# Reordering of the input-load, residual-load, max-row and stack transfers in the sync engine's per-step DMA program

A Trainium2 kernel in raw Bass, reviewed for correctness before it was run.

## The reference

~~~python
import numpy as np
import jax
import jax.numpy as jnp
def _softmax(x, axis=-1):
    return jax.nn.softmax(x, axis=axis)
def _gelu(x):
    return jax.nn.gelu(x, approximate=True)
def _silu(x):
    return jax.nn.silu(x)
def _sigmoid(x):
    return jax.nn.sigmoid(x)
def _layernorm(x, axis=-1, eps=1e-05):
    m = jnp.mean(x, axis=axis, keepdims=True)
    v = jnp.var(x, axis=axis, keepdims=True)
    return (x - m) / jnp.sqrt(v + eps)
def _scatter_add(tgt, idx, src, axis=0):
    return tgt.at[idx].add(src)
def _segment_sum(src, seg, n):
    return jax.ops.segment_sum(src, seg, n)
kernel_name = 'mk_seq_preln_d1_jaxref_r4_785af5'
def setup_inputs(seed: int=0):
    np.random.seed(seed)
    _w = jnp.asarray
    def _L0_attn_setup():
        import jax, jax.numpy as jnp
        import numpy as np
        SEQLEN, K, OLDK, HEADS = (512, 256, 256, 16)
        BASE = 10000.0
        def rope(x):
            t = x.shape[1]
            half = K // 2
            theta = 1.0 / BASE ** (jnp.arange(half, dtype=jnp.float32) / half)
            ang = jnp.arange(t, dtype=jnp.float32)[:, None] * theta[None, :]
            cos, sin = (jnp.cos(ang), jnp.sin(ang))
            xr = x.reshape(x.shape[0], t, half, 2)
            xe, xo = (xr[..., 0], xr[..., 1])
            re = xe * cos - xo * sin
            im = xe * sin + xo * cos
            return jnp.stack([re, im], axis=-1).reshape(x.shape)
        key = jax.random.key(seed)
        ks = jax.random.split(key, 5)
        b = 4
        x = jax.random.normal(ks[0], (b, SEQLEN, OLDK), jnp.float32)
        sc_in = 1.0 / np.sqrt(OLDK).astype(np.float32)
        Wq = jax.random.normal(ks[1], (K, OLDK), jnp.float32) * sc_in
        Wk = jax.random.normal(ks[2], (K, OLDK), jnp.float32) * sc_in
        Wv = jax.random.normal(ks[3], (K, OLDK), jnp.float32) * sc_in
        Wu = jax.random.normal(ks[4], (K, K), jnp.float32) * (1.0 / np.sqrt(K).astype(np.float32))
        bu = jnp.zeros((K,), jnp.float32)
        return {'x': x, 'Wq': Wq, 'Wk': Wk, 'Wv': Wv, 'Wu': Wu, 'bu': bu}
    _L0_attn_in = _L0_attn_setup()
    def _L0_ffn_setup():
        import jax, jax.numpy as jnp
        import numpy as np
        DIM = 256
        def _reference_tuple_inner(x, W_r, W_k, W_v, mu_r, mu_k):
            B, T, C = x.shape
            x_prev = jnp.concatenate([jnp.zeros((B, 1, C), x.dtype), x[:, :-1, :]], axis=1)
            xr = mu_r * x + (1.0 - mu_r) * x_prev
            xk = mu_k * x + (1.0 - mu_k) * x_prev
            r = jax.nn.sigmoid(jnp.einsum('btc,dc->btd', xr, W_r))
            k = jnp.einsum('btc,dc->btd', xk, W_k)
            k_act = jnp.square(jax.nn.relu(k))
            out = r * jnp.einsum('btc,dc->btd', k_act, W_v)
            new_state = x[:, -1, :]
            return (out, new_state)
        key = jax.random.key(seed)
        ks = jax.random.split(key, 6)
        B, T, C = (8, 512, DIM)
        x = jax.random.normal(ks[0], (B, T, C), dtype=jnp.float32)
        s = 1.0 / np.sqrt(C)
        W_r = jax.random.uniform(ks[1], (C, C), jnp.float32, -s, s)
        W_k = jax.random.uniform(ks[2], (C, C), jnp.float32, -s, s)
        W_v = jax.random.uniform(ks[3], (C, C), jnp.float32, -s, s)
        mu_r = jax.random.uniform(ks[4], (C,), jnp.float32)
        mu_k = jax.random.uniform(ks[5], (C,), jnp.float32)
        return {'x': x, 'W_r': W_r, 'W_k': W_k, 'W_v': W_v, 'mu_r': mu_r, 'mu_k': mu_k}
    _L0_ffn_in = _L0_ffn_setup()
    _d = {'L0_attn_x': _L0_attn_in['x'], 'L0_attn_Wq': _L0_attn_in['Wq'], 'L0_attn_Wk': _L0_attn_in['Wk'], 'L0_attn_Wv': _L0_attn_in['Wv'], 'L0_attn_Wu': _L0_attn_in['Wu'], 'L0_attn_bu': _L0_attn_in['bu'], 'L0_ffn_W_r': _L0_ffn_in['W_r'], 'L0_ffn_W_k': _L0_ffn_in['W_k'], 'L0_ffn_W_v': _L0_ffn_in['W_v'], 'L0_ffn_mu_r': _L0_ffn_in['mu_r'], 'L0_ffn_mu_k': _L0_ffn_in['mu_k']}
    _x0 = _d['L0_attn_x']
    _d['L0_attn_x'] = jax.random.normal(jax.random.fold_in(jax.random.key(seed), 1), (32, 512, 256), dtype=_x0.dtype)
    del _x0
    return _d
def reference(L0_attn_x, L0_attn_Wq, L0_attn_Wk, L0_attn_Wv, L0_attn_Wu, L0_attn_bu, L0_ffn_W_r, L0_ffn_W_k, L0_ffn_W_v, L0_ffn_mu_r, L0_ffn_mu_k):
    def _L0_attn_ref(x, Wq, Wk, Wv, Wu, bu):
        import jax, jax.numpy as jnp
        import numpy as np
        SEQLEN, K, OLDK, HEADS = (512, 256, 256, 16)
        BASE = 10000.0
        def rope(x):
            t = x.shape[1]
            half = K // 2
            theta = 1.0 / BASE ** (jnp.arange(half, dtype=jnp.float32) / half)
            ang = jnp.arange(t, dtype=jnp.float32)[:, None] * theta[None, :]
            cos, sin = (jnp.cos(ang), jnp.sin(ang))
            xr = x.reshape(x.shape[0], t, half, 2)
            xe, xo = (xr[..., 0], xr[..., 1])
            re = xe * cos - xo * sin
            im = xe * sin + xo * cos
            return jnp.stack([re, im], axis=-1).reshape(x.shape)
        b, t, _ = x.shape
        h = HEADS
        s = K // h
        q = rope(x @ Wq.T)
        k = rope(x @ Wk.T)
        v = x @ Wv.T
        q = q.reshape(b, t, h, s).transpose(0, 2, 1, 3)
        k = k.reshape(b, t, h, s).transpose(0, 2, 1, 3)
        v = v.reshape(b, t, h, s).transpose(0, 2, 1, 3)
        dot = jnp.einsum('bhqd,bhkd->bhqk', q, k) / jnp.sqrt(jnp.float32(s))
        att = jax.nn.softmax(dot, axis=-1)
        out = jnp.einsum('bhqk,bhkd->bhqd', att, v)
        out = out.transpose(0, 2, 1, 3).reshape(b, t, h * s)
        return out @ Wu.T + bu
    def _L0_ffn_ref(x, W_r, W_k, W_v, mu_r, mu_k):
        import jax, jax.numpy as jnp
        import numpy as np
        DIM = 256
        def _reference_tuple_inner(x, W_r, W_k, W_v, mu_r, mu_k):
            B, T, C = x.shape
            x_prev = jnp.concatenate([jnp.zeros((B, 1, C), x.dtype), x[:, :-1, :]], axis=1)
            xr = mu_r * x + (1.0 - mu_r) * x_prev
            xk = mu_k * x + (1.0 - mu_k) * x_prev
            r = jax.nn.sigmoid(jnp.einsum('btc,dc->btd', xr, W_r))
            k = jnp.einsum('btc,dc->btd', xk, W_k)
            k_act = jnp.square(jax.nn.relu(k))
            out = r * jnp.einsum('btc,dc->btd', k_act, W_v)
            new_state = x[:, -1, :]
            return (out, new_state)
        return _reference_tuple_inner(x, W_r, W_k, W_v, mu_r, mu_k)[0]
    x = L0_attn_x
    x = x + _L0_attn_ref(_layernorm(x, axis=-1), L0_attn_Wq, L0_attn_Wk, L0_attn_Wv, L0_attn_Wu, L0_attn_bu)
    x = x + _L0_ffn_ref(_layernorm(x, axis=-1), L0_ffn_W_r, L0_ffn_W_k, L0_ffn_W_v, L0_ffn_mu_r, L0_ffn_mu_k)
    return x
_drawn_inputs = setup_inputs
def setup_inputs(seed=0):
    import zlib
    import numpy as np
    out = dict(_drawn_inputs(seed))
    spreads = {'L0_attn_bu': (0.0, 0.1)}
    factors = {'L0_ffn_W_r': 3.16, 'L0_ffn_mu_r': 6.411}
    for name, (base, spread) in spreads.items():
        noise = np.random.default_rng([zlib.crc32(name.encode()), seed]).standard_normal(out[name].shape)
        drawn = base * np.exp(spread * noise) if base else spread * noise
        out[name] = jnp.asarray(drawn.astype(out[name].dtype))
    for name, factor in factors.items():
        out[name] = (out[name] * factor).astype(out[name].dtype)
    return out
~~~

## The kernel before

This version passed the check below.

Parts that the change does not touch are left out, as marked.

~~~python
from contextlib import ExitStack
import concourse.bass as bass
from concourse import mybir
ALU = mybir.AluOpType
ACT = mybir.ActivationFunctionType
AX = mybir.AxisListType
F32 = mybir.dt.float32
F32R = mybir.dt.float32r
BF16 = mybir.dt.bfloat16
P = 128
B, T, C = 32, 512, 256
H, D = 16, 16
HALF = D // 2
CB = C // P
TC = T // P
GH = 4
NG = H // GH
UNITS = NG * TC
SCORES = UNITS * GH
LEAD = 7
COPIES = 3
SROWS = COPIES * D
MROWS = 2
PAIRS = H // 2
VW = D + 1
SLOTS = 2
EPS = 1e-5
FIRST, LAST = -3, B + 1
LOOP_FROM, LOOP_PAIRS = 2, 13
CONSTS = 7
LOOP_TO = LOOP_FROM + 2 * LOOP_PAIRS
# ... lines 32 to 47 left out
def layer_kernel(nc, x, wq, wk, wv, wu, bu, w_r, w_k, w_v, mu_r, mu_k, cos_t, sin_t, out):
    scratch = nc.dram_tensor("parts_scratch", [2, 2, 2 * D, H * T], F32)
    with ExitStack() as ctx:
        def sb(name, shape, dt=F32):
            return ctx.enter_context(nc.sbuf_tensor(name, shape, dt))
        def sem(name):
            return ctx.enter_context(nc.semaphore(name))
        ident = sb("ident", [P, P])
        WEIGHTS = ("q", "k", "v", "u", "r", "fk", "fv")
# ... lines 57 to 80 left out
        mparts = sb("mparts", [GH * TC, MROWS, P], F32R)
        inv = sb("inv", [P, T // 32])
        attn = sb("attn", [P, T])
        attnT = sb("attnT", [P, CB, T])
        y = [sb(f"y{n}", [P, TC, C]) for n in range(2)]
        yn = sb("yn", [P, TC, C])
        ynT = sb("ynT", [P, CB, T + 1])
        sums = ynT[:, 0, 1:T + 1]
        stats2 = sb("stats2", [P, TC, 6])
        mv2 = sb("mv2", [P, TC, 2])
        rs2 = sb("rs2", [P, TC])
        nm2 = sb("nm2", [P, TC])
        ve2 = sb("ve2", [P, TC])
        mean2 = sb("mean2", [P, TC])
        mixT = yn[:, :, :].rearrange("p (o c) d -> p o (c d)", o=CB)
        xrT = sb("xrT", [P, CB, T])
        r_hi = sb("r_hi", [P, CB, T], F32R)
        r_lo = sb("r_lo", [P, CB, T], F32R)
        f_hi = sb("f_hi", [P, CB, T], F32R)
        f_lo = sb("f_lo", [P, CB, T], F32R)
        gate = sb("gate", [P, TC, C])
        st_ps = ctx.enter_context(nc.psum_tensor("st_ps", [P, 2, T], F32))
        s_ps = ctx.enter_context(nc.psum_tensor("s_ps", [P, 2, T], F32))
        pv_ps = ctx.enter_context(nc.psum_tensor("pv_ps", [P, 2, T], F32))
        d_ps = ctx.enter_context(nc.psum_tensor("d_ps", [P, 2, T], F32))
        w_qk_in, w_in, c_in, ident_ok, const_ok = sem("w_qk_in"), sem("w_in"), sem("c_in"), sem("ident_ok"), sem("const_ok")
        wT_ready, w_hi_done, wT_done = sem("wT_ready"), sem("w_hi_done"), sem("wT_done")
        x_in, xres_in, parts_out, stack_in = sem("x_in"), sem("xres_in"), sem("parts_out"), sem("stack_in")
        mrow_in, attn_in, out_stored = sem("mrow_in"), sem("attn_in"), sem("out_stored")
        st_ready, s_ready, pv_done = sem("st_ready"), sem("s_ready"), sem("pv_done")
        xT_ready, qk_ready, v_ready = sem("xT_ready"), sem("qk_ready"), sem("v_ready")
        mt_ready, wu_ready, yT_ready = sem("mt_ready"), sem("wu_ready"), sem("yT_ready")
        k_ready, r_ready, o_ready = sem("k_ready"), sem("r_ready"), sem("o_ready")
        exp_done, xn_done, xnT_done = sem("exp_done"), sem("xn_done"), sem("xnT_done")
        v_done, hi_done = sem("v_done"), sem("hi_done")
        yn_done, ynT_done = sem("yn_done"), sem("ynT_done")
        xnT_split = sem("xnT_split")
        r_hi_done, r_lo_done = sem("r_hi_done"), sem("r_lo_done")
        f_hi_done, f_lo_done = sem("f_hi_done"), sem("f_lo_done")
        a_hi_done, a_lo_done = sem("a_hi_done"), sem("a_lo_done")
        relu_done, tanh_done = sem("relu_done"), sem("tanh_done")
        max_done, msplit = sem("max_done"), sem("msplit")
        ln1_stat, ln2_stat = sem("ln1_stat"), sem("ln2_stat")
        ln1_scale, ln2_scale = sem("ln1_scale"), sem("ln2_scale")
        norm_step, attn_done = sem("norm_step"), sem("attn_done")
        res_done, gated = sem("res_done"), sem("gated")
        qk_done, rope_step = sem("qk_done"), sem("rope_step")
        sub2 = sem("sub2")
        bu_added, diff_done, shift_done = sem("bu_added"), sem("diff_done"), sem("shift_done")
        ksq_done, out_done = sem("ksq_done"), sem("out_done")
        dve_passed, sp_passed = sem("dve_passed"), sem("sp_passed")
        JOBS = [("O", -2, 1, gated, 2, 2), ("V", 1, 0, v_done, 2, 1), ("M", 0, 1, msplit, 8, 4),
                ("V", 1, 1, v_done, 2, 2), ("XT", 2, 0, xnT_split, 2, 1), ("XT", 2, 1, xnT_split, 2, 2),
                ("WU", -1, 0, res_done, 2, 1), ("WU", -1, 1, res_done, 2, 2), ("M", 0, 2, msplit, 8, 6),
                ("Q", 2, 0, qk_done, 4, 1), ("Q", 2, 1, qk_done, 4, 2),
                ("YT", -1, 0, ynT_done, 2, 1), ("YT", -1, 1, ynT_done, 2, 2),
                ("K", 2, 0, qk_done, 4, 3), ("M", 0, 3, msplit, 8, 8), ("K", 2, 1, qk_done, 4, 4),
                ("FK", -1, 0, relu_done, 2, 1), ("FK", -1, 1, relu_done, 2, 2),
                ("R", -1, 0, tanh_done, 2, 1), ("M", 1, 0, msplit, 8, 2), ("R", -1, 1, tanh_done, 2, 2),
                ("O", -1, 0, gated, 2, 1)]
        assert len(JOBS) % 2 == 0
        NUMBER = {(name, n): k for k, (name, _, n, *_) in enumerate(JOBS)}
        BANK = {job: k % 2 for job, k in NUMBER.items()}
        DENSE = ["O1", "V0", "V1", "XT", "WU0", "WU1", "Q0", "Q1", "YT", "K0", "K1", "FK0", "FK1", "R0", "R1", "O0"]
        MAX_T = {1: (0, 1), 5: (0, 2), 9: (0, 3), 13: (1, 0)}
        def bank_reader(b, n):
            while True:
                n -= 2
                if n < 0:
                    n += len(JOBS)
                    b = b.plus(-1)
                if b.i is None and b.add < FIRST:
                    return None
                _, d, _, done, per, k = JOBS[n]
                if b.plus(d).active():
                    return done, b.plus(d).count(per, k)
        def weight_bank(w):
            return (d_ps, st_ps, s_ps, pv_ps)[w // 2][:, w % 2, :]
        def steps(eng, body, first=FIRST):
            for b in range(first, LOOP_FROM):
                body(Seq(b), b % 2)
            with eng.Fori(0, LOOP_PAIRS) as i:
                for par in range(2):
                    body(Seq(LOOP_FROM + par, i), par)
            for b in range(LOOP_TO, LAST + 1):
                body(Seq(b), b % 2)
        def first(s):
            return s.i is None and s.add == 0
        def head_at(p):
            return PAIRS * (p % 2) + p // 2
        def row_max_at(b, u, j):
            n = GH * (u + LEAD) + j
            return (b, n) if n < SCORES else (b.plus(1), n - SCORES)
        def max_place(n):
            pair, half, qc = n // 8, 1 - n % 2, n % 8 // 2
            return half, pair, qc
        block = ctx.enter_context(nc.Block())
        @block.sync
        def _(sp):
            sp.dma_start(xn[:, :, :], x[0].rearrange("(c p) d -> p c d", p=P)).then_inc(x_in, 16)
            for w, src in enumerate((wq, wk, wv, wu, w_r, w_k, w_v)):
                dst, src = probs[:, w // GH, w % GH, :], src.rearrange("(o p) c -> p o c", p=P)
                if WEIGHTS[w] != "u":
                    sp.dma_start(dst.rearrange("p (o c) -> p o c", o=CB), src).then_inc(w_qk_in if w < 2 else w_in, 16)
                    continue
                for e in range(2):
                    for o in range(CB):
                        sp.dma_start(dst.rearrange("p (o i e c) -> p o i e c", o=CB, i=CB, e=2)[:, :, o, e, :],
                                     src.rearrange("p o (e i c) -> p o e i c", e=2, i=CB)[:, :, e, o, :]).then_inc(w_in, 16)
            sp.dma_start(cos_sb[:, :], cos_t).then_inc(c_in, 16)
            sp.dma_start(sin_sb[:, :], sin_t).then_inc(c_in, 16)
            sp.dma_start(bu_sb[:, :], bu.rearrange("(a c) -> a c", a=1).to_broadcast([P, C])).then_inc(c_in, 16)
            for n, mu in enumerate((mu_r, mu_k)):
                for o in range(CB):
                    sp.dma_start(mu_sb[:, n, o:o + 1],
                                 mu[o * P:(o + 1) * P].rearrange("(p a) -> p a", a=1)).then_inc(c_in, 16)
            def carry_wait(b):
                if b.i is not None:
                    sp.sem_inc(sp_passed, 1)
            def step(b, par):
                def store_out():
                    s = b.plus(-2)
                    if s.active():
                        n = s.index(sp)
                        sp.wait_ge(out_done, s.count(2, 2))
                        carry_wait(b)
                        sp.dma_start(out[n].rearrange("(c p) d -> p c d", p=P),
                                     gate[:, :, :]).then_inc(out_stored, 16)
                def load_stacks(go):
                    s = b.plus(1)
                    if not s.active():
                        return
                    if go == 0:
                        sp.wait_ge(parts_out, s.count(32, 32))
                        carry_wait(b)
                        if b.plus(-1).has(SCORES, SCORES):
                            sp.wait_ge(st_ready, b.plus(-1).count(SCORES, SCORES))
                    n = 1 - par
                    for half in range(2):
                        row, cols = 64 * half, slice(half * PAIRS * T, (half + 1) * PAIRS * T)
                        src_q, src_k = scratch[n, 0][:, cols], scratch[n, 1][:, cols]
                        twice = bass.AP(src_q.tensor, src_q.offset, [[H * T, D], [0, 2], [1, PAIRS * T]])
                        both = bass.AP(src_k.tensor, src_k.offset, [[H * T, D], [D * H * T, 2], [1, PAIRS * T]])
                        if go == 0:
                            pieces = ((q_st[n], row, 2 * D, twice), (k_st[n], row, 2 * D, both))
                        else:
                            pieces = ((q_st[n], row + 2 * D, D, src_q[D:2 * D]), (k_st[n], row + 2 * D, D, src_k[0:D]))
                        for dst, at, count, src in pieces:
                            sp.dma_start(dst[at:at + count, :, :].bitcast(F32).rearrange("p h t -> p (h t)"),
                                         src).then_inc(stack_in, 16)
                def move_attn(s, g):
                    if not s.active():
                        return
                    sp.wait_ge(attn_done, s.count(4, g + 1))
                    carry_wait(b)
                    if g == 0:
                        if s.plus(-1).has(2, 2):
                            sp.wait_ge(wu_ready, s.plus(-1).count(2, 2))
                    for j in range(GH):
                        row = P * (g // 2) + 64 * (j % 2) + D * (2 * (g % 2) + j // 2)
                        sp.dma_start(attnT[row % P:row % P + D, row // P, :],
                                     attn[32 * j:32 * j + D, :]).then_inc(attn_in, 16)
                def move_max(s, g):
                    if not s.active():
                        return
                    sp.wait_ge(msplit, s.count(8, 2 * g + 2))
                    dst = q_st[(s.add) % 2]
                    for half in range(2):
                        for m in range(MROWS):
                            row = 64 * half + SROWS + m
                            sp.dma_start(dst[row:row + 1, 2 * g:2 * g + 2, :].bitcast(F32)
                                         .rearrange("p h (c t) -> p (h c) t", c=TC),
                                         mparts[half * 2 * TC:(half + 1) * 2 * TC, m, :].bitcast(F32)).then_inc(mrow_in, 16)
                def load_residual():
                    if b.active():
                        n = b.index(sp)
                        if b.plus(-2).has(2, 2):
                            sp.wait_ge(out_done, b.plus(-2).count(2, 2))
                        carry_wait(b)
                        sp.dma_start(y[par][:, :, :], x[n].rearrange("(c p) d -> p c d", p=P)).then_inc(xres_in, 16)
                def load_x():
                    s = b.plus(3)
                    if s.active():
                        n = s.index(sp)
                        sp.wait_ge(xT_ready, b.plus(2).count(2, 2))
                        carry_wait(b)
                        sp.dma_start(xn[:, :, :], x[n].rearrange("(c p) d -> p c d", p=P)).then_inc(x_in, 16)
                def store_parts(s, half, t):
                    if s.active():
                        sp.wait_ge(sub2, s.count(2, t + 1))
                        carry_wait(b)
                        if s.plus(-2).has(128, 128):
                            sp.wait_ge(stack_in, s.plus(-2).count(128, 128))
                        sp.dma_start(scratch[half, t].rearrange("(k r i) (h c) -> (i h) (k r) c", k=2, r=2, h=H),
                                     parts[:, t, :, :, :].bitcast(F32).rearrange("p k r c -> p (k r) c")).then_inc(parts_out, 16)
                move_attn(b.plus(-1), 3)
                move_max(b, 1)
                store_out()
                store_parts(b.plus(1), 1 - par, 1)
                load_stacks(0)
                load_x()
                load_residual()
                move_max(b, 2)
                load_stacks(1)
                move_attn(b, 0)
                move_max(b, 3)
                move_attn(b, 1)
                move_max(b.plus(1), 0)
                move_attn(b, 2)
                store_parts(b.plus(2), par, 0)
            steps(sp, step, FIRST + 1)
            sp.wait_ge(out_stored, 16 * B)
        @block.gpsimd
        def _(pool):
            nc.gpsimd.memset(ident[:, :], 0.0).then_inc(ident_ok, 1)
            pool.wait_ge(ident_ok, 1)
            nc.gpsimd.affine_select(out=ident[:, :], in_=ident[:, :], compare_op=ALU.not_equal, fill=1.0, base=0,
                                    pattern=[[-1, P]], channel_multiplier=1).then_inc(ident_ok, 1)
            pool.wait_ge(ident_ok, 2)
            nc.gpsimd.memset(mhalf[:, :], -0.5).then_inc(const_ok, 1)
            pool.wait_ge(const_ok, 1)
            def step(b, par):
                def finish():
                    s = b.plus(-2)
                    if s.active():
                        for n in range(2):
                            pool.wait_ge(gated, s.count(2, n + 1))
                            t = gate[:, 2 * n:2 * n + 2, :]
                            nc.gpsimd.tensor_tensor(t, t, y[par][:, 2 * n:2 * n + 2, :], ALU.add).then_inc(out_done, 1)
                def add_bu():
                    s = b.plus(-1)
                    if s.active():
                        pool.wait_ge(xres_in, s.count(16, 16))
                        nc.gpsimd.tensor_tensor(y[1 - par][:, :, :], y[1 - par][:, :, :],
                                                bu_sb[:, :].rearrange("p (a c) -> p a c", a=1)
                                                .to_broadcast([P, TC, C]), ALU.add).then_inc(bu_added, 1)
                def rope_mults(t, r):
                    s = b.plus(2)
                    if s.active() and not first(s):
                        k = 6 * t + 2 * r
                        pool.wait_ge(qk_done, s.count(4, 2 * t + r + 1))
                        if r == 0:
                            if s.plus(-1).has(32, 32):
                                pool.wait_ge(parts_out, s.plus(-1).count(32, 32))
                            nc.gpsimd.tensor_tensor(rot[:, t, 1, :], rope_t[:, 0, :], sin_sb[:, :],
                                                    ALU.mult).then_inc(rope_step, 1)
                            nc.gpsimd.tensor_tensor(rot[:, t, 0, :], rope_t[:, 0, :], cos_sb[:, :],
                                                    ALU.mult).then_inc(rope_step, 1)
                        else:
                            pool.wait_ge(rope_step, s.count(12, k))
                            nc.gpsimd.tensor_tensor(rope_t[:, 0, :], rope_t[:, 1, :], cos_sb[:, :],
                                                    ALU.mult).then_inc(rope_step, 1)
                            pool.wait_ge(rope_step, s.count(12, k + 1))
                            nc.gpsimd.tensor_tensor(rope_t[:, 1, :], rope_t[:, 1, :], sin_sb[:, :],
                                                    ALU.mult).then_inc(rope_step, 1)
                def rope_sums(t):
                    s = b.plus(2)
                    if s.active() and not first(s):
                        pool.wait_ge(rope_step, s.count(12, 6 * t + 3))
                        nc.gpsimd.tensor_tensor(rot[:, t, 1, :], rot[:, t, 1, :], rope_t[:, 0, :],
                                                ALU.add).then_inc(rope_step, 1)
                        pool.wait_ge(rope_step, s.count(12, 6 * t + 4))
                        nc.gpsimd.tensor_tensor(rot[:, t, 0, :], rot[:, t, 0, :], rope_t[:, 1, :],
                                                ALU.subtract).then_inc(rope_step, 1)
                def low_parts(t):
                    s = b.plus(2)
                    if s.active() and not first(s):
                        pool.wait_ge(hi_done, s.count(2, t + 1))
                        nc.gpsimd.tensor_tensor(parts[:, t, 1, :, :], rot[:, t, :, :], parts[:, t, 0, :, :],
                                                ALU.subtract).then_inc(sub2, 1)
                def difference(o):
                    s = b.plus(-1)
                    if s.active():
                        pool.wait_ge(ynT_done, s.count(2, o + 1))
                        if s.plus(-1).has(2, o + 1):
                            pool.wait_ge(r_lo_done, s.plus(-1).count(2, o + 1))
                        nc.gpsimd.tensor_tensor(xrT[:, o, :], ynT[:, o, 1:T + 1], ynT[:, o, 0:T],
                                                ALU.subtract).then_inc(diff_done, 1)
                def low_r(o):
                    s = b.plus(-1)
                    if s.active():
                        pool.wait_ge(r_hi_done, s.count(2, o + 1))
                        nc.gpsimd.tensor_tensor(r_lo[:, o, :], xrT[:, o, :], r_hi[:, o, :],
                                                ALU.subtract).then_inc(r_lo_done, 1)
                def low_a(o):
                    s = b.plus(-1)
                    if s.active():
                        pool.wait_ge(a_hi_done, s.count(2, o + 1))
                        nc.gpsimd.tensor_tensor(f_lo[:, o, :], attnT[:, o, :], f_hi[:, o, :],
                                                ALU.subtract).then_inc(a_lo_done, 1)
                def low_f(k, o):
                    s = b.plus(-1)
                    if s.active():
                        pool.wait_ge(f_hi_done, s.count(4, 2 * k + o + 1))
                        nc.gpsimd.tensor_tensor(f_lo[:, o, :], mixT[:, o, :], f_hi[:, o, :],
                                                ALU.subtract).then_inc(f_lo_done, 1)
                def scales(s, n, stat, scale, ve, mean, rs, nm):
                    if s.active():
                        a, z = 2 * n, 2 * n + 2
                        pool.wait_ge(stat, s.count(6, 3 * n + 3))
                        nc.gpsimd.tensor_tensor(rs[:, a:z], ve[:, a:z], mhalf[:, :], ALU.pow).then_inc(scale, 1)
                        pool.wait_ge(scale, s.count(4, 2 * n + 1))
                        nc.gpsimd.tensor_tensor(nm[:, a:z], mean[:, a:z], rs[:, a:z], ALU.mult).then_inc(scale, 1)
                def square(o):
                    s = b.plus(-1)
                    if s.active():
                        pool.wait_ge(relu_done, s.count(2, o + 1))
                        nc.gpsimd.tensor_tensor(mixT[:, o, :], mixT[:, o, :], mixT[:, o, :], ALU.mult).then_inc(ksq_done, 1)
                finish()
                add_bu()
                low_a(0)
                low_a(1)
                for n in range(2):
                    scales(b.plus(-1), n, ln2_stat, ln2_scale, ve2, mean2, rs2, nm2)
                rope_mults(0, 0)
                rope_mults(0, 1)
                rope_sums(0)
                difference(0)
                difference(1)
                low_f(0, 0)
                low_f(0, 1)
                rope_mults(1, 0)
                low_r(0)
                rope_mults(1, 1)
                square(0)
                low_r(1)
                scales(b.plus(3), 0, ln1_stat, ln1_scale, ve1, mean1, rs1, nm1)
                low_parts(0)
                square(1)
                low_f(1, 0)
                low_f(1, 1)
                scales(b.plus(3), 1, ln1_stat, ln1_scale, ve1, mean1, rs1, nm1)
                rope_sums(1)
                low_parts(1)
            step(Seq(FIRST), FIRST % 2)
            for n in range(2):
                pool.wait_ge(const_ok, 3 * n + 1)
                nc.gpsimd.memset(v_ext[n][:, :, :], 1.0).then_inc(const_ok, 1)
                for half in range(2):
                    pool.wait_ge(const_ok, 3 * n + 2 + half)
                    nc.gpsimd.memset(k_st[n][64 * half + 32:64 * half + 64, :, :].bitcast(F32), 1.0).then_inc(const_ok, 1)
            pool.wait_ge(const_ok, 7)
            nc.gpsimd.memset(ynT[:, :, 0:1], 0.0).then_inc(const_ok, 1)
            pool.wait_ge(const_ok, 8)
            pool.wait_ge(c_in, 16 * CONSTS)
            steps(pool, step, FIRST + 1)
        @block.scalar
        def _(act):
            def step(b, par):
                def v_evac(n):
                    s = b.plus(1)
                    if s.active():
                        act.wait_ge(v_ready, s.count(2, n + 1))
                        if b.plus(-1).has(UNITS, UNITS):
                            act.wait_ge(pv_done, b.plus(-1).count(UNITS, UNITS))
                        nc.scalar.activation(
                            v_ext[1 - par][:, 2 * n:2 * n + 2, 0:H * VW].rearrange("p c (h d) -> p c h d", h=H)[:, :, :, 0:D],
                            d_ps[:, BANK["V", n], :].rearrange("p (c h d) -> p c h d", c=2, h=H), ACT.Copy).then_inc(v_done, 1)
                def xT_evac(n):
                    s = b.plus(2)
                    if s.active():
                        act.wait_ge(xT_ready, s.count(2, n + 1))
                        if s.plus(-1).has(2, 2):
                            act.wait_ge(v_ready, s.plus(-1).count(2, 2))
                        nc.scalar.activation(xnT_hi[:, n, :], d_ps[:, BANK["XT", n], :], ACT.Copy).then_inc(xnT_done, 1)
                def yT_evac(n):
                    s = b.plus(-1)
                    if s.active():
                        act.wait_ge(yT_ready, s.count(2, n + 1))
                        if s.plus(-1).has(4, 4):
                            act.wait_ge(shift_done, s.plus(-1).count(4, 4))
                        if b.has(NG, 1):
                            act.wait_ge(attn_done, b.count(NG, 1))
                        nc.scalar.activation(ynT[:, n, 1:T + 1], d_ps[:, BANK["YT", n], :], ACT.Copy).then_inc(ynT_done, 1)
                def norm1(c):
                    s = b.plus(2)
                    if s.active():
                        act.wait_ge(ln1_scale, s.count(4, 2 * (c // 2) + 2))
                        nc.scalar.activation(xn[:, c, :], xn[:, c, :], ACT.Identity, scale=rs1[:, c:c + 1],
                                             bias=nm1[:, c:c + 1]).then_inc(xn_done, 1)
                def norm2(n):
                    s = b.plus(-1)
                    if s.active():
                        act.wait_ge(ln2_scale, s.count(4, 2 * n + 2))
                        if s.plus(-1).has(4, 4):
                            act.wait_ge(f_lo_done, s.plus(-1).count(4, 4))
                        for c in (2 * n, 2 * n + 1):
                            nc.scalar.activation(yn[:, c, :], y[1 - par][:, c, :], ACT.Identity, scale=rs2[:, c:c + 1],
                                                 bias=nm2[:, c:c + 1]).then_inc(yn_done, 1)
                def qk_evac(t, r):
                    s = b.plus(2)
                    if s.active():
                        act.wait_ge(qk_ready, s.count(4, 2 * t + r + 1))
                        if s.has(12, 6 * t):
                            act.wait_ge(rope_step, s.count(12, 6 * t))
                        nc.scalar.activation(rope_t[:, r, :], d_ps[:, BANK["QK"[t], r], :],
                                             ACT.Copy).then_inc(qk_done, 1)
                def high(t):
                    s = b.plus(2)
                    if s.active():
                        act.wait_ge(rope_step, s.count(12, 6 * t + 6))
                        nc.scalar.activation(parts[:, t, 0, :, :], rot[:, t, :, :], ACT.Copy).then_inc(hi_done, 1)
                def relu(n):
                    s = b.plus(-1)
                    if s.active():
                        act.wait_ge(k_ready, s.count(2, n + 1))
# ... lines 487 to 880 left out
_INS = ["L0_attn_x", "L0_attn_Wq", "L0_attn_Wk", "L0_attn_Wv", "L0_attn_Wu", "L0_attn_bu",
        "L0_ffn_W_r", "L0_ffn_W_k", "L0_ffn_W_v", "L0_ffn_mu_r", "L0_ffn_mu_k"]
def kernel(**inputs):
# ... lines 884 to 893 left out
    for name, a in [(n, inputs[n]) for n in _INS] + list(tables.items()):
        a = np.ascontiguousarray(a)
        arrays[f"in_{name}_dram"] = a
        args.append(nc.dram_tensor(f"in_{name}_dram", a.shape, mybir.dt.from_np(a.dtype), kind="ExternalInput").ap())
    args.append(nc.dram_tensor("out_0_dram", (B, T, C), F32, kind="ExternalOutput").ap())
# ... lines 899 to 902 left out
~~~

## The change

The sync engine issues every transfer of a pipeline step from one in-order program. The change lets the transfers that the attention units need soonest, `move_max(b, 2)` and the second half of `load_stacks`, go ahead of the two bulk loads of `x`. `load_x()` now follows `load_stacks(1)` and `load_residual()` follows `move_attn(b, 0)`, since their data are needed only later in the step or in the next one. Amounts, destinations and semaphore totals stay the same.

~~~diff
--- before.py
+++ after.py
@@ -277,13 +277,13 @@
                 move_max(b, 1)
                 store_out()
                 store_parts(b.plus(1), 1 - par, 1)
                 load_stacks(0)
-                load_x()
-                load_residual()
                 move_max(b, 2)
                 load_stacks(1)
+                load_x()
                 move_attn(b, 0)
+                load_residual()
                 move_max(b, 3)
                 move_attn(b, 1)
                 move_max(b.plus(1), 0)
                 move_attn(b, 2)
~~~

## The check

The check is the build for the chip, then a run in the instruction-level simulator with its race detector on. The run must end, and the outputs must be finite and agree with the reference within bounds. The ways it can end:

A. it passes
B. a data race: two accesses to the same memory (SBUF, PSUM or DRAM) that nothing orders, a PSUM bank conflict among them
C. a semaphore race: a wait that different increments can meet, or an increment or clear that is not ordered with a wait and can change what the wait sees
D. deadlock or hang: instructions wait on each other for ever, whether the build finds the cycle, the simulator stops, or the run times out
E. NaN or inf turns up in an output or on the way
F. wrong values: finite, but they differ from the reference by more than the check allows
G. a read of memory that was never written or still holds another tile's data, or an access out of bounds
H. the build refuses the kernel: no space, an operand or instruction that the hardware rules do not allow, or a check of the builder such as low-precision accumulation
I. the chip stops the program with an error

## The review, before the run

The change only permutes calls inside the sync step. Each moved call keeps its own waits. Two questions remain: do the calls now issued earlier still have the ordering they need, and do the calls now issued later starve anyone?

**`load_residual`.** It writes `y[par]` after `out_done` of b-2, a wait that `store_out` has already made in the same step. It now follows a superset of its former predecessors. Its reader is `add_bu` in step b+1, on `xres_in`. Safe, and its removal from in front of other calls loses no ordering.

**`load_x`.** It writes `xn` after `xT_ready` of b+2, also behind a superset of waits. The new danger is a cycle: SP now waits on `msplit` count(8, 6) before it loads x[b+3]. A cycle needs the LN1 statistics of b+3 to precede the group-2 split in the unseen engine code. Pool runs `scales(b.plus(3), 0, ...)` only after `square(0)` and `low_r(1)`, well past job M2. The statistics therefore probably sit late, and a cycle is unlikely.

**Semaphore totals.**
- `stack_in` is still 8 × 16 = 128 per batch.
- `mrow_in`, `attn_in`, `x_in` and `xres_in` keep their counts and internal order.
- `sp_passed` keeps its number per step; only the residual and attn-0 increments swap. No visible code waits on it.

**`move_max(b, 2)` and `load_stacks(1)`.** Both lose the preceding wait on `xT_ready` of b+2. In steady state this is harmless. At b = 29 and 30 `load_x` is inactive, yet the old version ran the same calls without that wait. `st_ready` of b-1 covers reuse of the stacks, and `parts_out` covers the scratch read.

**Start-up, b = -1.** This place deserves the least trust. There par = 1, so `load_stacks` for batch 0 fills `q_st[0]` and `k_st[0]`. The second half writes `k_st[0]` rows 32..47 and 96..111 (`row + 2 * D`, D rows). Pool writes the same rows with `memset(k_st[n][64 * half + 32:64 * half + 64, ...], 1.0)`. These memsets come after Pool's `step(Seq(FIRST))`, and the sync block never waits on `const_ok`.

The old order was closed indirectly:
- `load_x` at b = -1 waits on `xT_ready` of batch 1.
- That transpose needs ACT's `norm1` of batch 1.
- `norm1` needs `ln1_scale` of batch 1, which Pool produces in step -2, after all its memsets.

In the new order SP has passed only these waits before `load_stacks(1)`:
- `xT_ready` of batch 0, whose `ln1_scale` came from Pool's step -3, before the memsets;
- `sub2` of batch 0;
- `parts_out` of batch 0.

Pool skips rope and low parts for batch 0 (`not first(s)`), so `sub2` of that batch comes from another engine. In the visible code it carries no ordering from the memsets. The DMA and the Pool memset then write the same bytes of `k_st[0]` with nothing between them. If the memset landed last, ones would replace key parts. A race detector reports the pair whatever the timing.

The second buffer is safe. `k_st[1]` is loaded at b = 0, after SP passed `xT_ready` of batch 1 in step -1.

One thing could rescue the first buffer: an unseen `const_ok` wait on ACT, DVE or PE upstream of batch 0's `sub2`. That is unlikely, because such a wait would put the long memsets on the start-up path that `step(Seq(FIRST))` and the `first(s)` exemption appear designed to avoid. `v_evac` also needs `v_ext` after its memset, but only in step -1, so a wait there would not help SP.

**Shapes, dtypes, numerics.** Nothing here changes. No new operand is built, so there is no new build rule to meet.

Chances: A 30%, B 56%, C 3%, D 7%, E 0.5%, F 2%, G 0.5%, H 0.5%, I 0.5%.

Forecast: B

## The result

The version failed with a data race.

~~~text
RaceCondition: Single-core race (core 0)
WRITE(k_st0) without proper synchronization with prior op WRITE(k_st0) which is Pool instruction #14, but this WRITE is only synchronized with Pool instructions through #12. The current op is SDMA packets on HWDGE queue of SP (qSPDynamicHW) engines 0,1,2,3,4,5,6,7,8,9,10,11,12,13,14,15 (#26 on engine 0).
Prior Instruction I-722 :  PL Memset wait:S[const_ok]>=2 out=[dt.float32@k_st0_set+131072:[[4096, 32], [1, 4096]]] mode=Const constant=1065353216  update:S[const_ok]++1
Current Instruction I-82 :  SP DMACopy out=[dt.float32@k_st0_set+131072:[[4096, 16], [1, 4096]]] in=[dt.float32@parts_scratch_set+262144:[[8192, 16], [1, 4096]]] queue=qSPDynamicHW mode=Copy oob_is_err=True cce_op=AluOpType.bypass single_packet=False ant_dge_precooked=True  update:S[stack_in]+=16
~~~

## The repair

A later version passed the same check. Against the failing version:

~~~diff
--- before.py
+++ after.py
@@ -204,18 +204,20 @@
                         n = s.index(sp)
                         sp.wait_ge(out_done, s.count(2, 2))
                         carry_wait(b)
                         sp.dma_start(out[n].rearrange("(c p) d -> p c d", p=P),
                                      gate[:, :, :]).then_inc(out_stored, 16)
                 def load_stacks(go):
                     s = b.plus(1)
                     if not s.active():
                         return
+                    if b.i is None and b.add <= 0:
+                        sp.wait_ge(const_ok, 7)
                     if go == 0:
                         sp.wait_ge(parts_out, s.count(32, 32))
                         carry_wait(b)
                         if b.plus(-1).has(SCORES, SCORES):
                             sp.wait_ge(st_ready, b.plus(-1).count(SCORES, SCORES))
                     n = 1 - par
                     for half in range(2):
                         row, cols = 64 * half, slice(half * PAIRS * T, (half + 1) * PAIRS * T)
                         src_q, src_k = scratch[n, 0][:, cols], scratch[n, 1][:, cols]
~~~

## Why

**The two writes.** The prior write is Pool's memset of `k_st[n][64 * half + 32:64 * half + 64, :, :]` to 1.0. In the message it waits for `const_ok` >= 2, which is `3 * n + 2 + half` at n = 0, half = 0. Its offset 131072 is 32 rows of 4096 elements, so it covers rows 32..63 of `k_st[0]`.

The current write is the key piece of `load_stacks(1)` at half 0. It writes `D` = 16 rows from row 32, out of `src_k[0:D]`. The source offset 262144 is 32 × 8192, the start of `scratch[0, 1]`. Rows 32..47 are written by both.

**Which trip.** SP's DMAs can be counted:
- 18 before the steps: 1 for x, 10 for weights, 7 constants.
- 2 in step -2: `load_x` and `store_parts`.
- In step -1: `store_parts`, the four pieces of `load_stacks(0)`, and the query piece of `load_stacks(1)`.

That makes 26. The next DMA is number 26 counted from zero, which agrees with `#26 on engine 0` if each DMA takes one number there. It is therefore the load for batch 0, in step b = -1.

**Why nothing orders them.** By that point SP had waited for `xT_ready` of batch 0 (in `load_x` of step -2), `sub2` of batch 0 and `parts_out` of batch 0. Pool's only work for batch 0 before the memsets is `scales(b.plus(3), ...)` in `step(Seq(FIRST))`. `rope_mults`, `rope_sums` and `low_parts` are all skipped by `not first(s)`.

In Pool's program the second half's `nm` multiply comes next before the `v_ext[0]` memset, and the `k_st[0]` memset follows that. If each takes one number, they are #12, #13 and #14. That matches "only synchronized with Pool instructions through #12".

**What the old order supplied.** `load_x()` in step -1 waits for `xT_ready` of batch 1. That needs ACT's `norm1` of batch 1, which waits for `ln1_scale` of batch 1. Pool produces it in step -2, after all its memsets. SP runs in order, so that wait, made before `load_stacks(1)`, also protected `k_st[0]`. The change put `load_x()` after `load_stacks(1)`, and this accidental edge was lost. Moving `load_residual()` plays no part: it and `move_max(b, 2)` issue nothing at b = -1.

**The repair.** The line that removes the fault is `sp.wait_ge(const_ok, 7)`, under `if b.i is None and b.add <= 0:`. Pool's increments of `const_ok` form a chain:
- 1 is `mhalf`.
- 2 to 4 are `v_ext[0]` and the two halves of `k_st[0]`.
- 5 to 7 are the same for slot 1.

A value of 7 means every `k_st` memset is complete. This cures the race, because SP now waits for the producer's own completion before it writes. It also covers half 1 (rows 96..111), which had the same gap by the code, although the tool stopped at the first pair.

The waits in step 0 are redundant after those in step -1. `load_stacks(0)` does not need the wait either, since it writes rows 0..31 and 64..95. The new order of the calls is kept.

**Not settled.** Lines 487 to 880 are left out, so the middle of the `xT_ready` chain and the engine behind batch 0's `sub2` are not visible. The message and the earlier pass agree with the account. Which write landed last in the failing run is not shown.

## On a chip

It could do harm: if the memset landed after the DMA, ones would replace key parts of batch 0 and its attention scores would be wrong with no error. The Trainium skill's page "Trainium Architecture — The Big Picture" calls unsynchronised concurrent access to the same memory a real hazard, and the code shows no wait between the two. Whether the timing ever lets the memset land last is not shown; the DMA sits behind batch 0's query and key projection and rope path, so it may usually come second.

## The review in hindsight

The forecast was right in letter, buffer, rows, trip and engines. The deciding step was to ask what SP had already waited for at b = -1, the first trip with an active stack load, and not only in steady state. The review followed `xT_ready` of batch 1 back through `norm1` and `ln1_scale` to Pool's step -2, and saw that `xT_ready` of batch 0 reaches back only to step -3, before the memsets. It then closed the other path by noting that `not first(s)` takes Pool out of batch 0's rope work, so in the visible code `sub2` carries nothing later from Pool. The tool's "through #12" against `#14` fits that account. By the code it also cleared `k_st[1]` correctly, through the wait SP makes in step -1. Its remaining doubt, a `const_ok` wait upstream in left-out code, was fair to keep open; the message shows that no such wait ordered the pair. No real flaw stands out.

## What to carry to other kernels

When calls are reordered in one engine's program, list the waits each moved call contains and ask which later calls relied on them, even for buffers the moved call never touches. Trace the first trips separately: one-time initialisation such as a memset may be ordered only through a long chain that starts with the second batch. A consumer that overwrites an initialised region should wait on the initialiser's own semaphore, as the repair does with `const_ok`, and not depend on an unrelated load's wait.
